# Projection jobs reordered so keys are stacked before the value product, operand parts handed to the DMA queue one at a time, and PE warm-up matmuls added

A Trainium2 kernel in raw Bass, reviewed for correctness before it was run.

## The reference

~~~python
import numpy as np
import jax
import jax.numpy as jnp
def _softmax(x, axis=-1):
    return jax.nn.softmax(x, axis=axis)
def _gelu(x):
    return jax.nn.gelu(x, approximate=True)
def _silu(x):
    return jax.nn.silu(x)
def _sigmoid(x):
    return jax.nn.sigmoid(x)
def _layernorm(x, axis=-1, eps=1e-05):
    m = jnp.mean(x, axis=axis, keepdims=True)
    v = jnp.var(x, axis=axis, keepdims=True)
    return (x - m) / jnp.sqrt(v + eps)
def _scatter_add(tgt, idx, src, axis=0):
    return tgt.at[idx].add(src)
def _segment_sum(src, seg, n):
    return jax.ops.segment_sum(src, seg, n)
kernel_name = 'mk_seq_preln_d1_jaxref_r8_2d3d94'
def setup_inputs(seed: int=0):
    np.random.seed(seed)
    _w = jnp.asarray
    def _L0_attn_setup():
        import jax, jax.numpy as jnp
        import numpy as np
        N_HEADS = 16
        ROPE_BASE = 10000.0
        def _rope_tables(seq_len, d_head, dtype):
            inv_freq = 1.0 / ROPE_BASE ** (jnp.arange(0, d_head, 2, dtype=jnp.float32) / d_head)
            t = jnp.arange(seq_len, dtype=jnp.float32)
            freqs = t[:, None] * inv_freq[None, :]
            return (jnp.cos(freqs).astype(dtype), jnp.sin(freqs).astype(dtype))
        def _apply_rope(x, cos, sin):
            half = x.shape[-1] // 2
            x1, x2 = (x[..., :half], x[..., half:])
            return jnp.concatenate([x1 * cos - x2 * sin, x2 * cos + x1 * sin], axis=-1)
        key = jax.random.key(seed)
        k1, k2, k3 = jax.random.split(key, 3)
        d_model = 128
        x = jax.random.normal(k1, (2, 256, d_model), dtype=jnp.float32)
        w_qkv = jax.random.normal(k2, (d_model, 3 * d_model), dtype=jnp.float32) * d_model ** (-0.5)
        w_out = jax.random.normal(k3, (d_model, d_model), dtype=jnp.float32) * d_model ** (-0.5)
        return {'x': x, 'w_qkv': w_qkv, 'w_out': w_out}
    _L0_attn_in = _L0_attn_setup()
    def _L0_ffn_setup():
        import jax, jax.numpy as jnp
        import numpy as np
        B, S, D = (8, 512, 128)
        E, R, K = (6, 16, 2)
        key = jax.random.key(seed)
        ks = jax.random.split(key, 9)
        sc = 0.02
        return {'x': jax.random.normal(ks[0], (B, S, D), jnp.float32), 'base_W': jax.random.normal(ks[1], (D, D), jnp.float32) * sc, 'base_b': jax.random.normal(ks[2], (D,), jnp.float32) * sc, 'shared_A': jax.random.normal(ks[3], (R, D), jnp.float32) * sc, 'shared_B': jax.random.normal(ks[4], (D, R), jnp.float32) * sc, 'routed_A': jax.random.normal(ks[5], (E, R, D), jnp.float32) * sc, 'routed_B': jax.random.normal(ks[6], (E, D, R), jnp.float32) * sc, 'router_W': jax.random.normal(ks[7], (E, D), jnp.float32) * sc, 'router_b': jax.random.normal(ks[8], (E,), jnp.float32) * sc}
    _L0_ffn_in = _L0_ffn_setup()
    _d = {'L0_attn_x': _L0_attn_in['x'], 'L0_attn_w_qkv': _L0_attn_in['w_qkv'], 'L0_attn_w_out': _L0_attn_in['w_out'], 'L0_ffn_base_W': _L0_ffn_in['base_W'], 'L0_ffn_base_b': _L0_ffn_in['base_b'], 'L0_ffn_shared_A': _L0_ffn_in['shared_A'], 'L0_ffn_shared_B': _L0_ffn_in['shared_B'], 'L0_ffn_routed_A': _L0_ffn_in['routed_A'], 'L0_ffn_routed_B': _L0_ffn_in['routed_B'], 'L0_ffn_router_W': _L0_ffn_in['router_W'], 'L0_ffn_router_b': _L0_ffn_in['router_b']}
    _x0 = _d['L0_attn_x']
    _d['L0_attn_x'] = jax.random.normal(jax.random.fold_in(jax.random.key(seed), 1), (1, 2048, 128), dtype=_x0.dtype)
    del _x0
    return _d
def reference(L0_attn_x, L0_attn_w_qkv, L0_attn_w_out, L0_ffn_base_W, L0_ffn_base_b, L0_ffn_shared_A, L0_ffn_shared_B, L0_ffn_routed_A, L0_ffn_routed_B, L0_ffn_router_W, L0_ffn_router_b):
    def _L0_attn_ref(x, w_qkv, w_out):
        import jax, jax.numpy as jnp
        import numpy as np
        N_HEADS = 16
        ROPE_BASE = 10000.0
        def _rope_tables(seq_len, d_head, dtype):
            inv_freq = 1.0 / ROPE_BASE ** (jnp.arange(0, d_head, 2, dtype=jnp.float32) / d_head)
            t = jnp.arange(seq_len, dtype=jnp.float32)
            freqs = t[:, None] * inv_freq[None, :]
            return (jnp.cos(freqs).astype(dtype), jnp.sin(freqs).astype(dtype))
        def _apply_rope(x, cos, sin):
            half = x.shape[-1] // 2
            x1, x2 = (x[..., :half], x[..., half:])
            return jnp.concatenate([x1 * cos - x2 * sin, x2 * cos + x1 * sin], axis=-1)
        B, S, D = x.shape
        H = N_HEADS
        dh = D // H
        scale = dh ** (-0.5)
        qkv = x @ w_qkv
        q, k, v = jnp.split(qkv, 3, axis=-1)
        def to_heads(t):
            return t.reshape(B, S, H, dh).transpose(0, 2, 1, 3)
        q, k, v = (to_heads(q), to_heads(k), to_heads(v))
        cos, sin = _rope_tables(S, dh, x.dtype)
        q = _apply_rope(q, cos, sin)
        k = _apply_rope(k, cos, sin)
        scores = jnp.einsum('bhqd,bhkd->bhqk', q, k) * scale
        causal = jnp.tril(jnp.ones((S, S), dtype=bool))
        scores = jnp.where(causal, scores, jnp.finfo(scores.dtype).min)
        attn = jax.nn.softmax(scores, axis=-1)
        out = jnp.einsum('bhqk,bhkd->bhqd', attn, v)
        out = out.transpose(0, 2, 1, 3).reshape(B, S, D)
        return out @ w_out
    def _L0_ffn_ref(x, base_W, base_b, shared_A, shared_B, routed_A, routed_B, router_W, router_b):
        import jax, jax.numpy as jnp
        import numpy as np
        B, S, D = (8, 512, 128)
        E, R, K = (6, 16, 2)
        base_out = jax.lax.stop_gradient(jnp.einsum('bsi,oi->bso', x, base_W) + base_b)
        shared_out = jnp.einsum('bsr,or->bso', jnp.einsum('bsi,ri->bsr', x, shared_A), shared_B)
        logits = jnp.einsum('bsi,ei->bse', x, router_W) + router_b
        gate = jax.nn.softmax(logits, axis=-1)
        topk_w, topk_i = jax.lax.top_k(gate, K)
        sparse_w = jnp.sum(jax.nn.one_hot(topk_i, E, dtype=gate.dtype) * topk_w[..., None], axis=-2)
        sparse_w = sparse_w / (jnp.sum(sparse_w, axis=-1, keepdims=True) + 1e-06)
        h = jnp.einsum('bsi,eri->bser', x, routed_A)
        routed_outs = jnp.einsum('bser,eor->bseo', h, routed_B)
        routed_out = jnp.einsum('bseo,bse->bso', routed_outs, sparse_w)
        return base_out + shared_out + routed_out
    x = L0_attn_x
    x = x + _L0_attn_ref(_layernorm(x, axis=-1), L0_attn_w_qkv, L0_attn_w_out)
    x = x + _L0_ffn_ref(_layernorm(x, axis=-1), L0_ffn_base_W, L0_ffn_base_b, L0_ffn_shared_A, L0_ffn_shared_B, L0_ffn_routed_A, L0_ffn_routed_B, L0_ffn_router_W, L0_ffn_router_b)
    return x
_drawn_inputs = setup_inputs
def setup_inputs(seed=0):
    import zlib
    import numpy as np
    out = dict(_drawn_inputs(seed))
    spreads = {}
    factors = {'L0_ffn_base_b': 2.956,
     'L0_ffn_shared_A': 3.329,
     'L0_ffn_shared_B': 3.351,
     'L0_ffn_routed_A': 4.586,
     'L0_ffn_routed_B': 4.614,
     'L0_ffn_router_W': 5.675,
     'L0_ffn_router_b': 8.0}
    for name, (base, spread) in spreads.items():
        noise = np.random.default_rng([zlib.crc32(name.encode()), seed]).standard_normal(out[name].shape)
        drawn = base * np.exp(spread * noise) if base else spread * noise
        out[name] = jnp.asarray(drawn.astype(out[name].dtype))
    for name, factor in factors.items():
        out[name] = (out[name] * factor).astype(out[name].dtype)
    return out
~~~

## The kernel before

This version passed the check below.

~~~python
from contextlib import ExitStack
import concourse.bass as bass
import numpy as np
from concourse import mybir
F32 = mybir.dt.float32
BF16 = mybir.dt.bfloat16
I32 = mybir.dt.int32
ALU = mybir.AluOpType
ACT = mybir.ActivationFunctionType
AX = mybir.AxisListType
P = 128
S = 2048
D = 128
H = 16
DH = D // H
NP = H // 2
CH = 512
NC = S // CH
TC = CH // P
NT = S // P
GH = 4
NG = H // GH
E, R = 6, 16
RD = R + E * R
SCALE = DH ** -0.5
EPS = 1e-5
BOUND = 60.0
MASKED = -3.0e38
ONE_ONE = float(np.array([0x3F803F80], np.uint32).view(np.float32)[0])
SLOTS = ((0, 0), (0, 1), (1, 0), (1, 1), (0, 2), (2, 0))
SHIFT = 2 * DH * len(SLOTS)
SHIFT_ROWS = 3
ROWS = SHIFT + 2 * SHIFT_ROWS
NS = 3
NPB = 7
LAG = 5
def plan():
    units, blocks = [], []
    for c in range(NC):
        for g in range(NG):
            work = [("full", kt) for kt in range(4 * c + 1)] + [("ends", 4 * c + 1), ("mid", 4 * c + 2)]
            for n, (kind, kt) in enumerate(work):
                diagonal = kt >= 4 * c
                mine = []
                for pair in ((0, 1),) if kind == "mid" else ((0,), (1,)):
                    mine.append(len(units))
                    units.append(dict(c=c, g=g, kind=kind, kt=kt, pairs=pair, diagonal=diagonal, block=len(blocks)))
                blocks.append(dict(c=c, g=g, kind=kind, kt=kt, units=mine, first=n == 0,
                                   last=n == len(work) - 1, diagonal=diagonal))
    return units, blocks
UNITS, BLOCKS = plan()
MASKS_THROUGH = [sum(u["diagonal"] for u in UNITS[:n + 1]) for n in range(len(UNITS))]
FIRST_UNIT = [next(n for n, u in enumerate(UNITS) if u["c"] == c) for c in range(NC)]
def pieces(unit_kind):
    return {"full": [(0, 0, CH, 0)],
            "ends": [(0, P, CH - P, 0), (2, CH - P, P, CH - P)],
            "mid": [(0, 2 * P, 2 * P, 0)]}[unit_kind]
PROJECT = ("T", "K", "KS", "Q", "QS", "V", "B", "S")
NO_PRODUCT = ("S", "W")
FINISH = ("N0", "N1", "A", "O", "X", "R", "W", "U", "F")
ROOM = {"T": 1.2, "K": 1.4, "KS": 4.5, "Q": 1.4, "QS": 5.0, "V": 1.6, "B": 1.0, "S": 7.0,
        "N0": 1.6, "N1": 1.6, "A": 1.4, "O": 5.5, "X": 1.4, "R": 4.0, "W": 5.0, "U": 1.4, "F": 6.0}
def schedule():
    jobs = [(name, 0) for name in PROJECT[:-1]] + [("T", 1), ("S", 0), ("K", 1)]
    first, at = len(jobs), {}
    for c in range(NC):
        begin = FIRST_UNIT[c]
        end = FIRST_UNIT[c + 1] if c + 1 < NC else len(UNITS)
        at_unit = begin + (LAG + 2 if c else 0)
        ahead = [(name, c + 1) for name in PROJECT[2 if c == 0 else 0:]] if c + 1 < NC else []
        behind = [(name, c - 1) for name in FINISH] if c else []
        spare = (end - begin) - 14 - sum(ROOM[name] for name, _ in ahead + behind)
        more = max(0.0, spare) / max(1, len(ahead + behind)) if c else 0.0
        for job in ahead + behind:
            at.setdefault(min(int(at_unit), end - 1), []).append(len(jobs))
            at_unit += ROOM[job[0]] + (more if job in behind else 0.0)
            jobs.append(job)
    tail = list(range(len(jobs), len(jobs) + len(FINISH)))
    jobs += [(name, NC - 1) for name in FINISH]
    return jobs, first, at, tail
JOBS, FIRST_JOBS, JOBS_AT, TAIL_JOBS = schedule()
JOB = {job: n for n, job in enumerate(JOBS)}
PRODUCTS = [sum(name not in NO_PRODUCT for name, _ in JOBS[:n + 1]) for n in range(len(JOBS))]
def build(nc, x, w_qkv, rope_c, rope_s, w_out, w_down, w_up, w_base, router_b, ident, head_sum,
          pick_sums, own_rows, lower, future, out):
    x_t = x.rearrange("(n p) d -> p n d", p=P)
    out_t = out.rearrange("(n p) d -> p n d", p=P)
    with ExitStack() as ctx:
        def sb(name, shape, dt=F32):
            return ctx.enter_context(nc.sbuf_tensor(name, shape, dt))
        def sem(name):
            return ctx.enter_context(nc.semaphore(name))
        wqkv = sb("wqkv", [P, 5, D])
        wout = sb("wout", [P, D])
        wdown = sb("wdown", [P, RD + E])
        wup = sb("wup", [RD + 1, D])
        wbase = sb("wbase", [P, D])
        rbias = sb("rbias", [P, E])
        idf = sb("idf", [P, P])
        idb = sb("idb", [P, P], BF16)
        hsum = sb("hsum", [P, H])
        pick = sb("pick", [P, GH * (DH + 1)])
        own = sb("own", [P, 2])
        low = sb("low", [P, E, E])
        fut = sb("fut", [P, P])
        futb = sb("futb", [P, P], BF16)
        cosT = sb("cosT", [P, 2, CH])
        sinT = sb("sinT", [P, 2, CH])
        xs = sb("xs", [P, NT, D])
        kst = sb("kst", [P, H, S], BF16)
        kpair = sb("kpair", [P, NP, CH], BF16)
        qst = sb("qst", [P, NP, S], BF16)
        va = sb("va", [P, NT, H, DH + 1])
        pbuf = sb("pbuf", [P, NPB, 2 * CH])
        oT = sb("oT", [P, 2, NG, CH])
        xn = sb("xn", [P, TC, D])
        xnT = sb("xnT", [P, CH])
        rot = sb("rot", [P, 2, CH])
        rest = sb("rest", [P, 2, CH])
        parts = sb("parts", [P, 2, 3, CH], BF16)
        stats = sb("stats", [P, TC, 6])
        mv = sb("mv", [P, TC, 2])
        var = sb("var", [P, TC])
        rstd = sb("rstd", [P, TC])
        sq = sb("sq", [P, TC])
        absmax = sb("absmax", [P, 2])
        kmax = sb("kmax", [P, 1])
        bnd = sb("bnd", [P, 1])
        bmax = sb("bmax", [1, 1])
        flag = sb("flag", [1, NC], I32)
        rec = sb("rec", [P, 2, H])
        att = sb("att", [P, TC, D])
        low_rank = sb("low_rank", [P, TC, P])
        lg = sb("lg", [P, TC, E])
        small = sb("small", [P, TC])
        chosen = sb("chosen", [P, TC])
        gate = sb("gate", [P, TC, E])
        above = sb("above", [P, TC, E, E])
        ties = sb("ties", [P, TC, E, E])
        rank = sb("rank", [P, TC, E])
        rmax = sb("rmax", [P, TC, H])
        mparts = sb("mparts", [P, TC, 2, SHIFT_ROWS, NP])
        mrest = sb("mrest", [P, TC, H])
        mbf = sb("mbf", [P, TC, H], BF16)
        mrow = sb("mrow", [2 * SHIFT_ROWS * NP, CH], BF16)
        ps = ctx.enter_context(nc.psum_tensor("ps", [P, NS, 2, CH], F32))
        po = ctx.enter_context(nc.psum_tensor("po", [P, CH], F32))
        pm = ctx.enter_context(nc.psum_tensor("pm", [P, CH], F32))
        def bank(n):
            name, c = JOBS[n]
            if c == 0 and name in ("K", "KS", "Q", "QS", "V"):
                at = ("K", "KS", "Q", "QS", "V").index(name)
                return ps[:, at // 2, at % 2, :]
            if n == TAIL_JOBS[1]:
                return ps[:, 0, 0, :]
            if n == TAIL_JOBS[-1]:
                return ps[:, 1, 0, :]
            return pm[:, :]
        def fed(n):
            if JOBS[n][1] == 0 and JOBS[n][0] in ("K", "KS", "Q", "QS", "V"):
                return 2
            if n == TAIL_JOBS[1]:
                return PRODUCTS[n - 1]
            return PRODUCTS[n]
        x_in = [sem(f"x_in{c}") for c in range(NC)]
        rope_in = [sem(f"rope_in{c}") for c in range(NC)]
        ident_in, qkv_in, const_in, ffn_in = sem("ident_in"), sem("qkv_in"), sem("const_in"), sem("ffn_in")
        zeroed = sem("zeroed")
        ones_set = sem("ones_set")
        vec = sem("vec")
        parts_ready = sem("parts_ready")
        keys_in = [sem(f"keys_in{c}") for c in range(NC)]
        queries_in = [sem(f"queries_in{c}") for c in range(NC)]
        keys_ready = sem("keys_ready")
        v_ready = sem("v_ready")
        flag_ready = sem("flag_ready")
        job_fed = sem("job_fed")
        job_full = sem("job_full")
        scores_ready = sem("scores_ready")
        exp_ready = sem("exp_ready")
        masked = sem("masked")
        block_done = sem("block_done")
        o_free = sem("o_free")
        logits_ready = sem("logits_ready")
        logits_exp = sem("logits_exp")
        y_ready = sem("y_ready")
        stored = sem("stored")
        max_scores = [sem(f"max_scores{c}") for c in range(NC)]
        max_taken = [sem(f"max_taken{c}") for c in range(NC)]
        max_vec = [sem(f"max_vec{c}") for c in range(NC)]
        max_rows = [sem(f"max_rows{c}") for c in range(NC)]
        max_stacked = [sem(f"max_stacked{c}") for c in range(NC)]
        block = ctx.enter_context(nc.Block())
        def at_flag(engine, c):
            engine.wait_ge(flag_ready, c + 1)
            return engine.value_load(flag[0:1, c:c + 1], min_val=0, max_val=1)
        @block.sync
        def _(sp):
            def load_chunk(c):
                cols = slice(c * CH, (c + 1) * CH)
                sp.dma_start(xs[:, c * TC:(c + 1) * TC, :], x_t[:, c * TC:(c + 1) * TC, :]).then_inc(x_in[c], 16)
                if c == 0:
                    sp.dma_start(idf[:, :], ident).then_inc(ident_in, 16)
                    sp.dma_start(wqkv[:, :, :], w_qkv).then_inc(qkv_in, 16)
                sp.dma_start(cosT[:, c % 2, :], rope_c[:, cols]).then_inc(rope_in[c], 16)
                sp.dma_start(sinT[:, c % 2, :], rope_s[:, cols]).then_inc(rope_in[c], 16)
            def stack(c):
                sp.wait_ge(parts_ready, 2 * c + 1)
                if c:
                    sp.wait_ge(keys_ready, c)
                for r, (part, _) in enumerate(SLOTS):
                    sp.dma_start(kpair[2 * r * DH:2 * (r + 1) * DH, :, :], parts[:, 0, part, :]).then_inc(keys_in[c], 16)
                sp.wait_ge(parts_ready, 2 * c + 2)
                for r, (_, part) in enumerate(SLOTS):
                    sp.dma_start(qst[2 * r * DH:2 * (r + 1) * DH, :, c * CH:(c + 1) * CH],
                                 parts[:, 1, part, :]).then_inc(queries_in[c], 16)
            def stack_maxima(c):
                with sp.If(at_flag(sp, c) > 0):
                    sp.wait_ge(max_rows[c], 1)
                    sp.dma_start(qst[SHIFT:SHIFT + 2 * SHIFT_ROWS, :, c * CH:(c + 1) * CH],
                                 mrow[:, :]).then_inc(max_stacked[c], 16)
                    sp.wait_ge(max_stacked[c], 16)
            def store(c):
                sp.wait_ge(y_ready, c + 1)
                sp.dma_start(out_t[:, c * TC:(c + 1) * TC, :], xs[:, c * TC:(c + 1) * TC, :]).then_inc(stored, 16)
            load_chunk(0)
            for dst, src in ((own, own_rows), (pick, pick_sums), (hsum, head_sum), (fut, future)):
                sp.dma_start(dst[:, :], src).then_inc(const_in, 16)
            sp.dma_start(low[:, :, :], lower).then_inc(const_in, 16)
            load_chunk(1)
            stack(0)
            for dst, src in ((wout, w_out), (wdown, w_down), (wup, w_up), (wbase, w_base), (rbias, router_b)):
                sp.dma_start(dst[:, :], src).then_inc(ffn_in, 16)
            stack_maxima(0)
            for c in range(1, NC):
                stack(c)
                if 2 <= c + 1 < NC:
                    load_chunk(c + 1)
                if c >= 2:
                    store(c - 2)
                stack_maxima(c)
            store(NC - 2)
            store(NC - 1)
            sp.wait_ge(stored, 16 * NC)
        @block.gpsimd
        def _(pool):
            nc.gpsimd.memset(qst[SHIFT:ROWS, :, :].bitcast(F32), 0.0).then_inc(zeroed, 1)
            for u, unit in enumerate(UNITS):
                if not unit["diagonal"]:
                    continue
                pool.wait_ge(exp_ready, u + 1)
                buf = pbuf[:, u % NPB, :]
                if unit["kind"] == "mid":
                    edges = [buf.rearrange("p (h q) -> p h q", h=4)[:, :, 0:P]]
                else:
                    heads = buf.rearrange("p (h q) -> p h q", h=2)
                    edges = [heads[:, :, place:place + P] for _, _, _, place in pieces(unit["kind"])]
                for edge in edges:
                    ins = nc.gpsimd.affine_select(out=edge, in_=edge, compare_op=ALU.is_ge, fill=0.0, base=0,
                                                  pattern=[[0, edge.shape[1]], [1, P]], channel_multiplier=-1)
                ins.then_inc(masked, 1)
        @block.scalar
        def _(act):
            for u, unit in enumerate(UNITS):
                act.wait_ge(scores_ready, u + 1)
                if u >= NPB:
                    act.wait_ge(block_done, UNITS[u - NPB]["block"] + 1)
                nc.scalar.activation(pbuf[:, u % NPB, :], ps[:, u % NS, :, :].rearrange("p b q -> p (b q)"),
                                     ACT.Exp, scale=SCALE).then_inc(exp_ready, 1)
                for n in JOBS_AT.get(u, ()):
                    if JOBS[n][0] == "R":
                        act.wait_ge(logits_ready, JOBS[n][1] + 1)
                        nc.scalar.activation(gate[:, :, :], lg[:, :, :], ACT.Exp).then_inc(logits_exp, 1)
            act.wait_ge(logits_ready, NC)
            nc.scalar.activation(gate[:, :, :], lg[:, :, :], ACT.Exp).then_inc(logits_exp, 1)
        @block.vector
        def _(dve):
            steps = [0]
            def then(ins):
                steps[0] += 1
                ins.then_inc(vec, 1)
                dve.wait_ge(vec, steps[0])
            def inverse_sqrt():
                then(nc.vector.tensor_scalar(var[:, :], mv[:, :, 1], EPS, None, ALU.add))
                then(nc.vector.tensor_scalar(rstd[:, :].bitcast(I32), var[:, :].bitcast(I32), -0.5, float(0x5F3759DF),
                                             ALU.mult, ALU.add))
                for _ in range(3):
                    then(nc.vector.tensor_tensor(sq[:, :], rstd[:, :], rstd[:, :], ALU.mult))
                    then(nc.vector.scalar_tensor_tensor(sq[:, :], sq[:, :], -0.5, var[:, :], ALU.mult, ALU.mult))
                    then(nc.vector.scalar_tensor_tensor(rstd[:, :], sq[:, :], 1.5, rstd[:, :], ALU.add, ALU.mult))
            def layernorm(src):
                for t in range(TC):
                    ins = nc.vector.bn_stats(stats[:, t, :], src(t))
                then(ins)
                for t in range(TC):
                    ins = nc.vector.bn_aggr(mv[:, t, :], stats[:, t, :])
                then(ins)
                inverse_sqrt()
                for t in range(TC):
                    ins = nc.vector.tensor_scalar(xn[:, t, :], src(t), mv[:, t, 0:1], rstd[:, t:t + 1],
                                                  ALU.subtract, ALU.mult)
                then(ins)
            def evacuate(block_index):
                b = BLOCKS[block_index]
                dve.wait_ge(block_done, block_index + 1)
                nc.vector.tensor_copy(oT[:, b["c"] % 2, b["g"], :], po[:, :]).then_inc(o_free, 1)
            def rotate(which, c, product, swapped):
                if not swapped:
                    dve.wait_ge(rope_in[c], 32)
                    then(nc.vector.tensor_tensor(rot[:, which, :], product, cosT[:, c % 2, :], ALU.mult))
                else:
                    then(nc.vector.tensor_tensor(rest[:, which, :], product, sinT[:, c % 2, :], ALU.mult))
                    then(nc.vector.tensor_tensor(rot[:, which, :], rot[:, which, :], rest[:, which, :], ALU.add))
            def split(which, c):
                if c:
                    dve.wait_ge(keys_in[c - 1], 16 * len(SLOTS))
                    dve.wait_ge(queries_in[c - 1], 16 * len(SLOTS))
                whole, left, part = rot[:, which, :], rest[:, which, :], parts[:, which, :, :]
                then(nc.vector.tensor_copy(part[:, 0, :], whole))
                then(nc.vector.tensor_tensor(left, whole, part[:, 0, :], ALU.subtract))
                then(nc.vector.tensor_copy(part[:, 1, :], left))
                nc.vector.tensor_tensor(part[:, 2, :], left, part[:, 1, :], ALU.subtract).then_inc(parts_ready, 1)
            def bound(c):
                then(nc.vector.tensor_reduce(absmax[:, :], rot[:, :, :], AX.X, ALU.max, apply_absolute_value=True))
                if c:
                    then(nc.vector.tensor_tensor(kmax[:, :], kmax[:, :], absmax[:, 0:1], ALU.max))
                else:
                    then(nc.vector.tensor_copy(kmax[:, :], absmax[:, 0:1]))
                then(nc.vector.tensor_tensor(bnd[:, :], absmax[:, 1:2], kmax[:, :], ALU.mult))
            def choose():
                shape = [P, TC, E, E]
                this, other = (gate[:, :, :].unsqueeze(3).broadcast_to(shape), gate[:, :, :].unsqueeze(2).broadcast_to(shape))
                per_token = small[:, :].unsqueeze(2).broadcast_to([P, TC, E])
                then(nc.vector.tensor_tensor(ties[:, :, :, :], other, this, ALU.is_equal))
                nc.vector.tensor_reduce(small[:, :], gate[:, :, :], AX.X, ALU.add)
                then(nc.vector.tensor_tensor(ties[:, :, :, :], ties[:, :, :, :],
                                             low[:, :, :].unsqueeze(1).broadcast_to(shape), ALU.mult))
                then(nc.vector.tensor_tensor(above[:, :, :, :], other, this, ALU.is_gt))
                then(nc.vector.tensor_tensor(above[:, :, :, :], above[:, :, :, :], ties[:, :, :, :], ALU.add))
                then(nc.vector.tensor_reduce(rank[:, :, :], above[:, :, :, :], AX.X, ALU.add))
                then(nc.vector.scalar_tensor_tensor(gate[:, :, :], rank[:, :, :], 1.5, gate[:, :, :], ALU.is_lt, ALU.mult))
                then(nc.vector.tensor_reduce(chosen[:, :], gate[:, :, :], AX.X, ALU.add))
                then(nc.vector.scalar_tensor_tensor(small[:, :], small[:, :], 1e-6, chosen[:, :], ALU.mult, ALU.add))
                then(nc.vector.reciprocal(small[:, :], small[:, :]))
                then(nc.vector.tensor_tensor(gate[:, :, :], gate[:, :, :], per_token, ALU.mult))
            def take(n):
                name, c = JOBS[n]
                if name not in NO_PRODUCT:
                    dve.wait_ge(job_full, PRODUCTS[n])
                tiles = slice(c * TC, (c + 1) * TC)
                product = bank(n)
                by_tile = product.rearrange("p (t d) -> p t d", t=TC)
                if name in ("T", "A", "X"):
                    then(nc.vector.tensor_copy(xnT[:, :], product))
                elif name in ("K", "KS", "Q", "QS"):
                    which = 0 if name[0] == "K" else 1
                    rotate(which, c, product, len(name) == 2)
                    if len(name) == 2:
                        split(which, c)
                    if name == "QS":
                        bound(c)
                elif name == "V":
                    nc.vector.tensor_copy(va[:, tiles, :, 0:DH],
                                          product.rearrange("p (t h d) -> p t h d", t=TC, h=H)).then_inc(v_ready, 1)
                    dve.wait_ge(v_ready, c + 1)
                elif name == "S":
                    dve.wait_ge(keys_in[c], 16 * len(SLOTS))
                    for e in range(2):
                        ins = nc.vector.tensor_scalar(kst[0:ROWS, e::2, c * CH:(c + 1) * CH], kpair[0:ROWS, :, :],
                                                      own[0:ROWS, e:e + 1], None, ALU.mult)
                    ins.then_inc(keys_ready, 1)
                elif name == "B":
                    then(nc.vector.tensor_reduce(bmax[:, :], product[0:1, 0:H], AX.X, ALU.max))
                    nc.vector.tensor_scalar(flag[0:1, c:c + 1], bmax[:, :], BOUND / SCALE, None,
                                            ALU.is_gt).then_inc(flag_ready, 1)
                elif name[0] == "N":
                    two = slice(2 * int(name[1]), 2 * int(name[1]) + 2)
                    heads = product[:, 0:2 * H * (DH + 1)].rearrange("p (t h d) -> p t h d", t=2, h=H)
                    then(nc.vector.reciprocal(rec[:, :, :], heads[:, :, :, DH]))
                    then(nc.vector.tensor_tensor(att[:, two, :].rearrange("p t (h d) -> p t h d", h=H),
                                                 heads[:, :, :, 0:DH],
                                                 rec[:, :, :].unsqueeze(3).broadcast_to([P, 2, H, DH]), ALU.mult))
                elif name == "O":
                    then(nc.vector.tensor_tensor(xs[:, tiles, :], by_tile, xs[:, tiles, :], ALU.add))
                    layernorm(lambda t: xs[:, c * TC + t, :])
                elif name == "R":
                    dve.wait_ge(ffn_in, 16 * 5)
                    nc.vector.tensor_copy(low_rank[:, :, 0:RD], by_tile[:, :, 0:RD])
                    then(nc.vector.tensor_tensor(lg[:, :, :], by_tile[:, :, RD:RD + E],
                                                 rbias[:, :].unsqueeze(1).broadcast_to([P, TC, E]), ALU.add))
                    then(nc.vector.tensor_reduce(small[:, :], lg[:, :, :], AX.X, ALU.max))
                    nc.vector.tensor_tensor(lg[:, :, :], lg[:, :, :], small[:, :].unsqueeze(2).broadcast_to([P, TC, E]),
                                            ALU.subtract).then_inc(logits_ready, 1)
                elif name == "W":
                    dve.wait_ge(logits_exp, c + 1)
                    choose()
                    routed = low_rank[:, :, R:RD].rearrange("p t (e r) -> p t e r", e=E)
                    then(nc.vector.tensor_tensor(routed, routed,
                                                 gate[:, :, :].unsqueeze(3).broadcast_to([P, TC, E, R]), ALU.mult))
                elif name == "U":
                    then(nc.vector.tensor_copy(att[0:RD + 1, :, :].rearrange("p t d -> p (t d)"), product[0:RD + 1, :]))
                elif name == "F":
                    nc.vector.tensor_tensor(xs[:, tiles, :], by_tile, xs[:, tiles, :], ALU.add).then_inc(y_ready, 1)
                    dve.wait_ge(y_ready, c + 1)
                if n + 1 < len(JOBS) and JOBS[n + 1][0] == "T":
                    normalise(JOBS[n + 1][1])
                if n + 1 < len(JOBS) and JOBS[n + 1][0] not in NO_PRODUCT:
                    nc.vector.engine_nop().then_inc(job_fed, 1)
            def normalise(c):
                dve.wait_ge(x_in[c], 16)
                layernorm(lambda t: xs[:, c * TC + t, :])
            def row_maxima(c):
                with dve.If(at_flag(dve, c) > 0):
                    for t in range(TC):
                        width = (c * TC + t + 1) * P
                        with dve.Fori(0, NP) as pair:
                            for e in range(2):
                                dve.wait_ge(max_scores[c], t * H + pair * 2 + (e + 1))
                                nc.vector.tensor_reduce(
                                    rmax[:, t, bass.ds(pair * 2 + e, 1)],
                                    ps[:, :, :, :].rearrange("p a b q -> p (a b q)")[:, 0:width],
                                    AX.X, ALU.max).then_inc(max_taken[c], 1)
                    dve.wait_ge(max_taken[c], TC * H)
                    n = [0]
                    def after(ins):
                        n[0] += 1
                        ins.then_inc(max_vec[c], 1)
                        dve.wait_ge(max_vec[c], n[0])
                    after(nc.vector.tensor_scalar(mrest[:, :, :], rmax[:, :, :], -1.0, None, ALU.mult))
                    by_half = mbf[:, :, :].rearrange("p t (n e) -> p t e n", e=2)
                    for part in range(SHIFT_ROWS):
                        after(nc.vector.tensor_copy(mbf[:, :, :], mrest[:, :, :]))
                        for t in range(TC):
                            after(nc.vector.tensor_copy(mparts[:, t, :, part, :], by_half[:, t, :, :]))
                        if part + 1 < SHIFT_ROWS:
                            after(nc.vector.tensor_tensor(mrest[:, :, :], mrest[:, :, :], mbf[:, :, :], ALU.subtract))
                    dve.wait_ge(max_scores[c], TC * H + 1)
                    nc.vector.tensor_copy(mrow[:, :], ps[0:2 * SHIFT_ROWS * NP, 0, 0, :]).then_inc(max_rows[c], 1)
                    dve.wait_ge(max_rows[c], 1)
                nc.vector.engine_nop()
            nc.vector.memset(po[:, :], 0.0).then_inc(ones_set, 1)
            nc.vector.memset(va[:, :, :, DH:DH + 1], 1.0).then_inc(ones_set, 1)
            nc.vector.memset(kpair[SHIFT:ROWS, :, :].bitcast(F32), ONE_ONE).then_inc(ones_set, 1)
            nc.vector.memset(low_rank[:, :, RD:P], 1.0).then_inc(ones_set, 1)
            normalise(0)
            nc.vector.engine_nop().then_inc(job_fed, 1)
            for n in range(FIRST_JOBS):
                take(n)
                if n == 0:
                    dve.wait_ge(ident_in, 16)
                    dve.wait_ge(const_in, 16 * 5)
                    nc.vector.tensor_copy(idb[:, :], idf[:, :]).then_inc(ones_set, 1)
                    nc.vector.tensor_copy(futb[:, :], fut[:, :]).then_inc(ones_set, 1)
            row_maxima(0)
            ends = {b["units"][-1] + LAG: n for n, b in enumerate(BLOCKS) if b["last"]}
            for u in range(len(UNITS)):
                if u in FIRST_UNIT[1:]:
                    row_maxima(FIRST_UNIT.index(u))
                if u in ends:
                    evacuate(ends[u])
                for n in JOBS_AT.get(u, ()):
                    take(n)
            evacuate(len(BLOCKS) - 1)
            for n in TAIL_JOBS:
                take(n)
        @block.tensor
        def _(pe):
            def scores(u):
                unit = UNITS[u]
                c, g, kt = unit["c"], unit["g"], unit["kt"]
                if u >= NS:
                    pe.wait_ge(exp_ready, u - NS + 1)
                per_pair = len(unit["pairs"])
                for at, pair in enumerate(unit["pairs"]):
                    for e in range(2):
                        head = g * GH + pair * 2 + e
                        for dk, q0, n, place in pieces(unit["kind"]):
                            bank = e if per_pair == 1 else at
                            place += 0 if per_pair == 1 else e * 2 * P
                            key = (kt + dk) * P
                            q = c * CH + q0
                            ins = nc.tensor.matmul(ps[:, u % NS, bank, place:place + n], kst[0:ROWS, head, key:key + P],
                                                   qst[0:ROWS, g * 2 + pair, q:q + n], start=True, stop=True)
                ins.then_inc(scores_ready, 1)
            def values(b):
                blk = BLOCKS[b]
                last_unit = blk["units"][-1]
                if blk["diagonal"]:
                    pe.wait_ge(masked, MASKS_THROUGH[last_unit])
                else:
                    pe.wait_ge(exp_ready, last_unit + 1)
                if blk["first"]:
                    pe.wait_ge(v_ready, blk["c"] + 1)
                    group = blk["c"] * NG + blk["g"]
                    if group:
                        pe.wait_ge(o_free, group)
                what = pieces(blk["kind"])
                for i, (dk, q0, n, place) in enumerate(what):
                    for j in range(GH):
                        head = blk["g"] * GH + j
                        if blk["kind"] == "mid":
                            buf, at = last_unit, j * 2 * P
                        else:
                            buf, at = blk["units"][j // 2], (j % 2) * CH + place
                        ins = nc.tensor.matmul(po[32 * j:32 * j + DH + 1, q0:q0 + n], va[:, blk["kt"] + dk, head, :],
                                               pbuf[:, buf % NPB, at:at + n], start=blk["first"],
                                               stop=blk["last"] and i + 1 == len(what), skip_group_check=True)
                ins.then_inc(block_done, 1)
            def base(product):
                for t in range(TC):
                    nc.tensor.matmul(product[:, t * P:(t + 1) * P], xnT[:, t * P:(t + 1) * P], wbase[:, :],
                                     start=t == 0, stop=False, skip_group_check=True)
            def job(n):
                name, c = JOBS[n]
                if name in NO_PRODUCT:
                    return
                pe.wait_ge(job_fed, fed(n))
                product = bank(n)
                tile = lambda t: slice(t * P, (t + 1) * P)
                if name in ("T", "A", "X"):
                    src = {"T": xn, "A": att, "X": xn}[name]
                    for t in range(TC):
                        ins = nc.tensor.transpose(product[:, tile(t)], src[:, t, :], idf[:, :])
                elif name in ("K", "KS", "Q", "QS"):
                    which = ("K", "KS", "Q", "QS").index(name)
                    ins = nc.tensor.matmul(product, wqkv[:, which, :], xnT[:, :], start=True, stop=True)
                elif name == "V":
                    for t in range(TC):
                        ins = nc.tensor.matmul(product[:, tile(t)], xnT[:, tile(t)], wqkv[:, 4, :], start=True, stop=True)
                elif name == "B":
                    pe.wait_ge(const_in, 16 * 5)
                    ins = nc.tensor.matmul(product[0:1, 0:H], bnd[:, :], hsum[:, :], start=True, stop=True)
                elif name[0] == "N":
                    pe.wait_ge(o_free, (c + 1) * NG)
                    width = GH * (DH + 1)
                    for i in range(2):
                        for g in range(NG):
                            at = (i * NG + g) * width
                            ins = nc.tensor.matmul(product[:, at:at + width], oT[:, c % 2, g, tile(2 * int(name[1]) + i)],
                                                   pick[:, :], start=True, stop=True)
                elif name == "O":
                    pe.wait_ge(ffn_in, 16 * 5)
                    for t in range(TC):
                        ins = nc.tensor.matmul(product[:, tile(t)], xnT[:, tile(t)], wout[:, :], start=True, stop=True)
                elif name == "R":
                    for t in range(TC):
                        ins = nc.tensor.matmul(product[:, t * P:t * P + RD + E], xnT[:, tile(t)], wdown[:, :],
                                               start=True, stop=True)
                    if n in TAIL_JOBS:
                        ins.then_inc(job_full, 1)
                        base(bank(TAIL_JOBS[-1]))
                        return
                elif name == "U":
                    for t in range(TC):
                        ins = nc.tensor.transpose(product[0:RD + 1, tile(t)], low_rank[:, t, 0:RD + 1], idf[:, :])
                elif name == "F":
                    if n not in TAIL_JOBS:
                        base(product)
                    for t in range(TC):
                        ins = nc.tensor.matmul(product[:, tile(t)], att[0:RD + 1, t, :], wup[:, :], start=False, stop=True,
                                               skip_group_check=True)
                ins.then_inc(job_full, 1)
            def row_maxima(c):
                with pe.If(at_flag(pe, c) > 0):
                    if c:
                        pe.wait_ge(exp_ready, FIRST_UNIT[c])
                    for t in range(TC):
                        tile = c * TC + t
                        keys = (tile + 1) * P
                        with pe.Fori(0, NP) as pair:
                            for e in range(2):
                                if t == 0 and e == 0:
                                    with pe.If(pair > 0):
                                        pe.wait_ge(max_taken[c], pair * 2)
                                    pe.nop()
                                else:
                                    pe.wait_ge(max_taken[c], t * H + pair * 2 + e)
                                for k0 in range(0, keys, CH):
                                    n = min(CH, keys - k0)
                                    bank = k0 // CH
                                    edge = k0 + n == keys
                                    ins = nc.tensor.matmul(ps[:, bank // 2, bank % 2, 0:n],
                                                           qst[0:ROWS, bass.ds(pair, 1), tile * P:(tile + 1) * P],
                                                           kst[0:ROWS, bass.ds(pair * 2 + e, 1), k0:k0 + n],
                                                           start=True, stop=not edge, skip_group_check=True)
                                ins = nc.tensor.matmul(ps[:, bank // 2, bank % 2, n - P:n], idb[:, :], futb[:, :],
                                                       start=False, stop=True, skip_group_check=True)
                                ins.then_inc(max_scores[c], 1)
                    pe.wait_ge(max_taken[c], TC * H)
                    pe.wait_ge(max_vec[c], 1 + SHIFT_ROWS * (1 + TC) + SHIFT_ROWS - 1)
                    rows = 2 * SHIFT_ROWS * NP
                    for t in range(TC):
                        ins = nc.tensor.transpose(ps[0:rows, 0, 0, t * P:(t + 1) * P],
                                                  mparts[:, t, :, :, :].rearrange("p a b n -> p (a b n)"), idf[:, :])
                    ins.then_inc(max_scores[c], 1)
                    pe.wait_ge(max_stacked[c], 16)
                pe.nop()
            pe.wait_ge(ident_in, 16)
            pe.wait_ge(qkv_in, 16)
            for n in range(FIRST_JOBS):
                job(n)
            pe.wait_ge(ones_set, 6)
            pe.wait_ge(zeroed, 1)
            due = {}
            for b, blk in enumerate(BLOCKS):
                due.setdefault(blk["units"][-1] + LAG, []).append(b)
            for u in range(len(UNITS)):
                if u in FIRST_UNIT:
                    c = FIRST_UNIT.index(u)
                    pe.wait_ge(keys_ready, c + 1)
                    pe.wait_ge(queries_in[c], 16 * len(SLOTS))
                    row_maxima(c)
                scores(u)
                for b in due.get(u, ()):
                    values(b)
                for n in JOBS_AT.get(u, ()):
                    job(n)
            for u in range(len(UNITS), len(UNITS) + LAG):
                for b in due.get(u, ()):
                    values(b)
            for n in TAIL_JOBS:
                job(n)
def rope_tables(order):
    inv = (np.float32(1.0) / np.float32(10000.0) ** (np.arange(0, DH, 2, dtype=np.float32) / np.float32(DH))).astype(np.float32)
    angle = (np.arange(S, dtype=np.float32)[:, None] * inv[None, :]).astype(np.float32)
    half = DH // 2
    d = order % DH
    cos, sin = np.cos(angle), np.sin(angle)
    sign = np.where(d < half, -1.0, 1.0).astype(np.float32)
    return np.ascontiguousarray(cos[:, d % half].T), np.ascontiguousarray((sin[:, d % half] * sign).T)
def kernel(L0_attn_x, L0_attn_w_qkv, L0_attn_w_out, L0_ffn_base_W, L0_ffn_base_b, L0_ffn_shared_A,
           L0_ffn_shared_B, L0_ffn_routed_A, L0_ffn_routed_B, L0_ffn_router_W, L0_ffn_router_b):
    from concourse import bacc
    from concourse.bass_utils import run_bass_kernel_spmd
    e, d, n = np.meshgrid(np.arange(2), np.arange(DH), np.arange(NP), indexing="ij")
    order = ((2 * n + e) * DH + d).reshape(-1)
    swapped = ((2 * n + e) * DH + (d + DH // 2) % DH).reshape(-1)
    w = np.asarray(L0_attn_w_qkv)
    w_q, w_k, w_v = w[:, :D], w[:, D:2 * D], w[:, 2 * D:]
    cos, sin = rope_tables(order)
    arrays = {
        "x": np.asarray(L0_attn_x).reshape(S, D),
        "w_qkv": np.stack([w_k[:, order], w_k[:, swapped], w_q[:, order], w_q[:, swapped], w_v], axis=1),
        "rope_c": cos,
        "rope_s": sin,
        "w_out": np.asarray(L0_attn_w_out),
        "w_down": np.concatenate([np.asarray(L0_ffn_shared_A), np.asarray(L0_ffn_routed_A).reshape(E * R, D),
                                  np.asarray(L0_ffn_router_W)]).T,
        "w_up": np.concatenate([np.asarray(L0_ffn_shared_B).T,
                                np.asarray(L0_ffn_routed_B).transpose(0, 2, 1).reshape(E * R, D),
                                np.asarray(L0_ffn_base_b)[None, :]]),
        "w_base": np.asarray(L0_ffn_base_W).T,
        "router_b": np.broadcast_to(np.asarray(L0_ffn_router_b)[None, :], (P, E)),
        "ident": np.eye(P, dtype=np.float32),
        "head_sum": (order[:, None] // DH == np.arange(H)[None, :]).astype(np.float32),
        "pick_sums": np.eye(P, dtype=np.float32).reshape(P, GH, P // GH)[:, :, :DH + 1].reshape(P, -1),
        "own_rows": (np.concatenate([np.arange(SHIFT) // DH % 2, np.arange(P - SHIFT) // SHIFT_ROWS])[:, None]
                     == np.arange(2)[None, :]).astype(np.float32),
        "lower": np.broadcast_to(np.tril(np.ones((E, E), np.float32), -1)[None], (P, E, E)),
        "future": np.triu(np.full((P, P), MASKED, np.float32), 1),
    }
    arrays = {name: np.ascontiguousarray(a) for name, a in arrays.items()}
    nc = bacc.Bacc("TRN2", target_bir_lowering=False, num_devices=1)
    args = {name: nc.dram_tensor(f"{name}_dram", a.shape, F32, kind="ExternalInput").ap() for name, a in arrays.items()}
    out = nc.dram_tensor("out_dram", (S, D), F32, kind="ExternalOutput").ap()
    build(nc, **args, out=out)
    result = run_bass_kernel_spmd(nc, [{f"{name}_dram": a for name, a in arrays.items()}], core_ids=[0])
    return result.results[0]["out_dram"].reshape(1, S, D)
~~~

## The change

The change shortens the start-up and keeps the PE array clocked up. Each bf16 part of the split keys and queries now raises `parts_ready` on its own, so the sync queue can stack it while the next part is still being computed. `S` and `B` move ahead of `V`, so attention scores can start sooner and the `B` product overlaps the key masking on the vector engine. Dummy matmuls into a spare score bank run before the first job and between the tail jobs to hold the PE clock.

~~~diff
--- before.py
+++ after.py
@@ -30,8 +30,10 @@
 SLOTS = ((0, 0), (0, 1), (1, 0), (1, 1), (0, 2), (2, 0))
 SHIFT = 2 * DH * len(SLOTS)
 SHIFT_ROWS = 3
 ROWS = SHIFT + 2 * SHIFT_ROWS
+K_ORDER = sorted((part, slot) for slot, (part, _) in enumerate(SLOTS))
+Q_ORDER = sorted((part, slot) for slot, (_, part) in enumerate(SLOTS))
 NS = 3
 NPB = 7
 LAG = 5
 def plan():
@@ -54,21 +56,51 @@
 def pieces(unit_kind):
     return {"full": [(0, 0, CH, 0)],
             "ends": [(0, P, CH - P, 0), (2, CH - P, P, CH - P)],
             "mid": [(0, 2 * P, 2 * P, 0)]}[unit_kind]
-PROJECT = ("T", "K", "KS", "Q", "QS", "V", "B", "S")
+PROJECT = ("T", "K", "KS", "Q", "QS", "S", "B", "V")
+NO_PRODUCT = ("S", "W")
+FINISH = ("N0", "N1", "A", "O", "X", "R", "W", "U", "F")
+ROOM = {"T": 1.3, "K": 1.4, "KS": 4.6, "Q": 1.4, "QS": 4.0, "S": 3.6, "B": 1.2, "V": 7.0,
+        "N0": 1.6, "N1": 1.6, "A": 1.4, "O": 6.5, "X": 1.4, "R": 4.0, "W": 5.0, "U": 1.6, "F": 7.0}
+WARM = {"N0": 3, "A": 4, "O": 3, "X": 22, "R": 3, "U": 26, "F": 3}
+WARM_START = 14
+FIRST_AT = 4
+def plan():
+    units, blocks = [], []
+    for c in range(NC):
+        for g in range(NG):
+            work = [("full", kt) for kt in range(4 * c + 1)] + [("ends", 4 * c + 1), ("mid", 4 * c + 2)]
+            for n, (kind, kt) in enumerate(work):
+                diagonal = kt >= 4 * c
+                mine = []
+                for pair in ((0, 1),) if kind == "mid" else ((0,), (1,)):
+                    mine.append(len(units))
+                    units.append(dict(c=c, g=g, kind=kind, kt=kt, pairs=pair, diagonal=diagonal, block=len(blocks)))
+                blocks.append(dict(c=c, g=g, kind=kind, kt=kt, units=mine, first=n == 0,
+                                   last=n == len(work) - 1, diagonal=diagonal))
+    return units, blocks
+UNITS, BLOCKS = plan()
+MASKS_THROUGH = [sum(u["diagonal"] for u in UNITS[:n + 1]) for n in range(len(UNITS))]
+FIRST_UNIT = [next(n for n, u in enumerate(UNITS) if u["c"] == c) for c in range(NC)]
+def pieces(unit_kind):
+    return {"full": [(0, 0, CH, 0)],
+            "ends": [(0, P, CH - P, 0), (2, CH - P, P, CH - P)],
+            "mid": [(0, 2 * P, 2 * P, 0)]}[unit_kind]
+PROJECT = ("T", "K", "KS", "Q", "QS", "S", "B", "V")
 NO_PRODUCT = ("S", "W")
 FINISH = ("N0", "N1", "A", "O", "X", "R", "W", "U", "F")
 ROOM = {"T": 1.2, "K": 1.4, "KS": 4.5, "Q": 1.4, "QS": 5.0, "V": 1.6, "B": 1.0, "S": 7.0,
         "N0": 1.6, "N1": 1.6, "A": 1.4, "O": 5.5, "X": 1.4, "R": 4.0, "W": 5.0, "U": 1.4, "F": 6.0}
 def schedule():
-    jobs = [(name, 0) for name in PROJECT[:-1]] + [("T", 1), ("S", 0), ("K", 1)]
+    jobs = [(name, 0) for name in PROJECT]
     first, at = len(jobs), {}
+    at_unit = FIRST_AT
     for c in range(NC):
         begin = FIRST_UNIT[c]
         end = FIRST_UNIT[c + 1] if c + 1 < NC else len(UNITS)
-        at_unit = begin + (LAG + 2 if c else 0)
-        ahead = [(name, c + 1) for name in PROJECT[2 if c == 0 else 0:]] if c + 1 < NC else []
+        at_unit = max(at_unit, begin + (LAG + 2 if c else 0))
+        ahead = [(name, c + 1) for name in PROJECT] if c + 1 < NC else []
         behind = [(name, c - 1) for name in FINISH] if c else []
         spare = (end - begin) - 14 - sum(ROOM[name] for name, _ in ahead + behind)
         more = max(0.0, spare) / max(1, len(ahead + behind)) if c else 0.0
         for job in ahead + behind:
@@ -166,8 +198,9 @@
         rope_in = [sem(f"rope_in{c}") for c in range(NC)]
         ident_in, qkv_in, const_in, ffn_in = sem("ident_in"), sem("qkv_in"), sem("const_in"), sem("ffn_in")
         zeroed = sem("zeroed")
         ones_set = sem("ones_set")
+        warm_ready = sem("warm_ready")
         vec = sem("vec")
         parts_ready = sem("parts_ready")
         keys_in = [sem(f"keys_in{c}") for c in range(NC)]
         queries_in = [sem(f"queries_in{c}") for c in range(NC)]
@@ -204,15 +237,15 @@
                     sp.dma_start(wqkv[:, :, :], w_qkv).then_inc(qkv_in, 16)
                 sp.dma_start(cosT[:, c % 2, :], rope_c[:, cols]).then_inc(rope_in[c], 16)
                 sp.dma_start(sinT[:, c % 2, :], rope_s[:, cols]).then_inc(rope_in[c], 16)
             def stack(c):
-                sp.wait_ge(parts_ready, 2 * c + 1)
                 if c:
                     sp.wait_ge(keys_ready, c)
-                for r, (part, _) in enumerate(SLOTS):
+                for part, r in K_ORDER:
+                    sp.wait_ge(parts_ready, 6 * c + part + 1)
                     sp.dma_start(kpair[2 * r * DH:2 * (r + 1) * DH, :, :], parts[:, 0, part, :]).then_inc(keys_in[c], 16)
-                sp.wait_ge(parts_ready, 2 * c + 2)
-                for r, (_, part) in enumerate(SLOTS):
+                for part, r in Q_ORDER:
+                    sp.wait_ge(parts_ready, 6 * c + 3 + part + 1)
                     sp.dma_start(qst[2 * r * DH:2 * (r + 1) * DH, :, c * CH:(c + 1) * CH],
                                  parts[:, 1, part, :]).then_inc(queries_in[c], 16)
             def stack_maxima(c):
                 with sp.If(at_flag(sp, c) > 0):
@@ -315,11 +348,14 @@
                 if c:
                     dve.wait_ge(keys_in[c - 1], 16 * len(SLOTS))
                     dve.wait_ge(queries_in[c - 1], 16 * len(SLOTS))
                 whole, left, part = rot[:, which, :], rest[:, which, :], parts[:, which, :, :]
-                then(nc.vector.tensor_copy(part[:, 0, :], whole))
+                done = 6 * c + 3 * which
+                nc.vector.tensor_copy(part[:, 0, :], whole).then_inc(parts_ready, 1)
+                dve.wait_ge(parts_ready, done + 1)
                 then(nc.vector.tensor_tensor(left, whole, part[:, 0, :], ALU.subtract))
-                then(nc.vector.tensor_copy(part[:, 1, :], left))
+                nc.vector.tensor_copy(part[:, 1, :], left).then_inc(parts_ready, 1)
+                dve.wait_ge(parts_ready, done + 2)
                 nc.vector.tensor_tensor(part[:, 2, :], left, part[:, 1, :], ALU.subtract).then_inc(parts_ready, 1)
             def bound(c):
                 then(nc.vector.tensor_reduce(absmax[:, :], rot[:, :, :], AX.X, ALU.max, apply_absolute_value=True))
                 if c:
@@ -403,9 +439,9 @@
                     nc.vector.tensor_tensor(xs[:, tiles, :], by_tile, xs[:, tiles, :], ALU.add).then_inc(y_ready, 1)
                     dve.wait_ge(y_ready, c + 1)
                 if n + 1 < len(JOBS) and JOBS[n + 1][0] == "T":
                     normalise(JOBS[n + 1][1])
-                if n + 1 < len(JOBS) and JOBS[n + 1][0] not in NO_PRODUCT:
+                if n + 1 < len(JOBS) and name not in ("R", "S"):
                     nc.vector.engine_nop().then_inc(job_fed, 1)
             def normalise(c):
                 dve.wait_ge(x_in[c], 16)
                 layernorm(lambda t: xs[:, c * TC + t, :])
@@ -441,8 +477,9 @@
             nc.vector.memset(po[:, :], 0.0).then_inc(ones_set, 1)
             nc.vector.memset(va[:, :, :, DH:DH + 1], 1.0).then_inc(ones_set, 1)
             nc.vector.memset(kpair[SHIFT:ROWS, :, :].bitcast(F32), ONE_ONE).then_inc(ones_set, 1)
             nc.vector.memset(low_rank[:, :, RD:P], 1.0).then_inc(ones_set, 1)
+            nc.vector.memset(xnT[:, :], 0.0).then_inc(warm_ready, 1)
             normalise(0)
             nc.vector.engine_nop().then_inc(job_fed, 1)
             for n in range(FIRST_JOBS):
                 take(n)
@@ -594,8 +631,13 @@
                                                   mparts[:, t, :, :, :].rearrange("p a b n -> p (a b n)"), idf[:, :])
                     ins.then_inc(max_scores[c], 1)
                     pe.wait_ge(max_stacked[c], 16)
                 pe.nop()
+            def keep_warm(times, zeros):
+                for _ in range(times):
+                    nc.tensor.matmul(ps[:, NS - 1, 1, :], zeros[0:ROWS, 0:P], zeros[0:ROWS, 0:CH], start=True, stop=True)
+            pe.wait_ge(warm_ready, 1)
+            keep_warm(WARM_START, xnT[:, :].bitcast(BF16))
             pe.wait_ge(ident_in, 16)
             pe.wait_ge(qkv_in, 16)
             for n in range(FIRST_JOBS):
                 job(n)
@@ -618,8 +660,9 @@
             for u in range(len(UNITS), len(UNITS) + LAG):
                 for b in due.get(u, ()):
                     values(b)
             for n in TAIL_JOBS:
+                keep_warm(WARM.get(JOBS[n][0], 0), kst[:, 0, :])
                 job(n)
 def rope_tables(order):
     inv = (np.float32(1.0) / np.float32(10000.0) ** (np.arange(0, DH, 2, dtype=np.float32) / np.float32(DH))).astype(np.float32)
     angle = (np.arange(S, dtype=np.float32)[:, None] * inv[None, :]).astype(np.float32)
~~~

## The check

The check is the build for the chip, then a run in the instruction-level simulator with its race detector on. The run must end, and the outputs must be finite and agree with the reference within bounds. The ways it can end:

A. it passes
B. a data race: two accesses to the same memory (SBUF, PSUM or DRAM) that nothing orders, a PSUM bank conflict among them
C. a semaphore race: a wait that different increments can meet, or an increment or clear that is not ordered with a wait and can change what the wait sees
D. deadlock or hang: instructions wait on each other for ever, whether the build finds the cycle, the simulator stops, or the run times out
E. NaN or inf turns up in an output or on the way
F. wrong values: finite, but they differ from the reference by more than the check allows
G. a read of memory that was never written or still holds another tile's data, or an access out of bounds
H. the build refuses the kernel: no space, an operand or instruction that the hardware rules do not allow, or a check of the builder such as low-precision accumulation
I. the chip stops the program with an error

## The review, before the run

**Job counts.** `job_fed` now rises after every job except R, S and the last one.
- Chunk 0 starts at 1; T, K, KS, Q and QS raise it to 6, which is `PRODUCTS` for B. S adds nothing, B gives 7 and V gives 8.
- In FINISH, R is skipped and W feeds U. Counts match for every chunk.
- B may run during S. From DVE it needs only `bnd` and `pm`, and both are finished with by the waited steps of QS. Safe.

**Parts.** `split` adds three increments per call, with `done = 6 * c + 3 * which`.
- The sync engine waits `6 * c + part + 1` for K and three more for Q. Only DVE increments, in order.
- `K_ORDER` and `Q_ORDER` keep the slot as `r`, so the stacked rows do not move.
- Reuse of `parts` is held by `keys_in[c - 1]` and `queries_in[c - 1]` at 96. Reuse of `kpair` is held by `keys_ready`. Safe.

**Schedule.** The second ROOM wins, and the repeated `plan` is identical.
- PROJECT(1) falls on units 4 to 19. T(2) begins at unit 27, and F(0) is clipped to unit 71.
- `normalise(2)` follows V(1), and `load_chunk(2)` follows `stack(1)`, so `x_in[2]` arrives.
- Each engine takes jobs at the same unit in the same order. No cycle was found.

**Warm matmuls.**
- The first set reads `xnT` after `warm_ready`. The later overwrite by T(0) waits `job_full`, behind them on PE.
- They write `ps[:, 2, 1, :]`, which no first job uses.
- In the tail, the last `values` waits for `masked`, so every exp has finished reading `ps`. `kst[:, 0, :]` is written and finite. Safe.

**Score banks at start-up: least trust.** Chunk 0 borrows score banks for its products. `at // 2, at % 2` puts K, KS, Q, QS and V at `ps[0,0]`, `ps[0,1]`, `ps[1,0]`, `ps[1,1]` and `ps[2,0]`. DVE must have read each bank before PE writes scores there.
- `scores(u)` waits only `if u >= NS`, so units 0, 1 and 2 have no wait of their own.
- They rely on `pe.wait_ge(keys_ready, c + 1)`, `queries_in[0]` and `flag_ready` in `at_flag`.
- In the old order V preceded B and S, so `keys_ready` from S(0) proved that V's bank had been read.
- In the new order DVE runs S(0), B(0), then V(0). `keys_ready` and `flag_ready` are both raised before the V copy `nc.vector.tensor_copy(va[:, tiles, :, 0:DH], ...)` reads `ps[:, 2, 0, :]`.

PE issues V(0) straight after B(0), because `fed` returns 2. It then waits for the flag and issues units 0, 1 and 2. Unit 2 is an "ends" unit with one pair, so `bank = e`; its e = 0 matmuls cover columns 0 to 511 of `ps[:, 2, 0, :]`.

The first `v_ready` wait is in `values(0)` at unit 6. The first `JOBS_AT` entry is unit 4, and the first `exp_ready` wait is unit 3. `ones_set`, `zeroed` and `queries_in` all come from work that does not follow the V copy. Nothing orders that DVE read before the PE write.

By time the copy probably wins: about 660 ns, against four 512-column matmuls plus the flag load. The values could therefore come out right, but a detector that follows semaphores sees an unordered PSUM read and write. The Trainium skill's page "PSUM — Partial Sum Buffer" says a TensorE write meeting a VectorE read on one bank and quadrant is an error that the hardware does not arbitrate. Waiting for `v_ready` at 1 before unit 2 would close it.

**Numerics.** The arithmetic is unchanged; only the order moved.

Chances: A 9%, B 82%, C 2%, D 2%, E 1%, F 2%, G 1%, H 1%, I 0%.

Forecast: B

## The result

The version failed with a data race.

~~~text
PsumBankConflict: PSUM bank conflict (core 0): PE WRITE(ps) and the earlier DVE READ(ps) both use PSUM bank 4, partitions 0-31, and nothing orders them: the earlier instruction is DVE instruction #60 and engine PE is only synchronized with DVE instructions through #58. Two engines may not access one 2048-byte PSUM bank within the same 32-partition quadrant at the same time, reads included and whether or not their bytes overlap (here partitions 0-127 on DVE and 0-127 on PE): the bank is one single-ported RAM per partition and the hardware does not arbitrate. On trn2 the NEFF runs to completion and NRT reports TRAINIUM_NC_ERROR_TYPE_PSUM_COLLISION (NRT_EXEC_COMPLETED_WITH_ERR, code 1004), a colliding read can return corrupted data and a colliding Activation or DVE write is mostly dropped; measured for every pairing of a PE write, an Activation read or write and a DVE read or write in one block, clean across quadrants and across banks. Order the two with a semaphore wait, or put them on different banks. (neuron-cc's scheduler fences such pairs, in a pass concourse does not run; Tile serializes the accesses to each PSUM bank.)
Prior Instruction I-1371 : DVE TensorCopy wait:S[job_full]>=7 out=[dt.float32@va_set:[[2304, 128], [9, 64], [1, 8]]] in=[dt.float32@ps_set+2048:[[3072, 128], [1, 512]]]  update:S[v_ready]++1
Current Instruction I-2992 :  PE Matmult out=[dt.float32@ps_set+2048:[[3072, 128], [1, 384]]] in=[dt.bfloat16@qst_set+128:[[16384, 102], [1, 384]], dt.bfloat16@kst_set+128:[[32768, 102], [1, 128]]] start_tensor_calc=True stop_tensor_calc=True tile_size=(128, 128) tile_position=(0, 0) 
~~~

## The repair

A later version passed the same check. Against the failing version:

~~~diff
--- before.py
+++ after.py
@@ -65,32 +65,6 @@
 WARM = {"N0": 3, "A": 4, "O": 3, "X": 22, "R": 3, "U": 26, "F": 3}
 WARM_START = 14
 FIRST_AT = 4
-def plan():
-    units, blocks = [], []
-    for c in range(NC):
-        for g in range(NG):
-            work = [("full", kt) for kt in range(4 * c + 1)] + [("ends", 4 * c + 1), ("mid", 4 * c + 2)]
-            for n, (kind, kt) in enumerate(work):
-                diagonal = kt >= 4 * c
-                mine = []
-                for pair in ((0, 1),) if kind == "mid" else ((0,), (1,)):
-                    mine.append(len(units))
-                    units.append(dict(c=c, g=g, kind=kind, kt=kt, pairs=pair, diagonal=diagonal, block=len(blocks)))
-                blocks.append(dict(c=c, g=g, kind=kind, kt=kt, units=mine, first=n == 0,
-                                   last=n == len(work) - 1, diagonal=diagonal))
-    return units, blocks
-UNITS, BLOCKS = plan()
-MASKS_THROUGH = [sum(u["diagonal"] for u in UNITS[:n + 1]) for n in range(len(UNITS))]
-FIRST_UNIT = [next(n for n, u in enumerate(UNITS) if u["c"] == c) for c in range(NC)]
-def pieces(unit_kind):
-    return {"full": [(0, 0, CH, 0)],
-            "ends": [(0, P, CH - P, 0), (2, CH - P, P, CH - P)],
-            "mid": [(0, 2 * P, 2 * P, 0)]}[unit_kind]
-PROJECT = ("T", "K", "KS", "Q", "QS", "S", "B", "V")
-NO_PRODUCT = ("S", "W")
-FINISH = ("N0", "N1", "A", "O", "X", "R", "W", "U", "F")
-ROOM = {"T": 1.2, "K": 1.4, "KS": 4.5, "Q": 1.4, "QS": 5.0, "V": 1.6, "B": 1.0, "S": 7.0,
-        "N0": 1.6, "N1": 1.6, "A": 1.4, "O": 5.5, "X": 1.4, "R": 4.0, "W": 5.0, "U": 1.4, "F": 6.0}
 def schedule():
     jobs = [(name, 0) for name in PROJECT]
     first, at = len(jobs), {}
@@ -507,6 +481,8 @@
                 c, g, kt = unit["c"], unit["g"], unit["kt"]
                 if u >= NS:
                     pe.wait_ge(exp_ready, u - NS + 1)
+                elif u == NS - 1:
+                    pe.wait_ge(v_ready, 1)
                 per_pair = len(unit["pairs"])
                 for at, pair in enumerate(unit["pairs"]):
                     for e in range(2):
~~~

## Which parts matter

Each of these was run through the same check:

- only the part of the repair at lines 68 to 93 (from `def plan():`) of the failing version: failed with a data race, as before
- only the part of the repair at lines 510 to 510 (from `per_pair = len(unit["pairs"])`) of the failing version: passed the check

## Why

**The fault.** In chunk 0 the first jobs borrow score banks. `return ps[:, at // 2, at % 2, :]` puts V at `ps[:, 2, 0, :]`, which is PSUM bank 4. That is offset 2048 in a row of 3072, as the message prints. The vector engine empties it with `nc.vector.tensor_copy(va[:, tiles, :, 0:DH],` and raises `v_ready`. PE later uses the same bank for the scores of unit 2.

The change makes the order `PROJECT = ("T", "K", "KS", "Q", "QS", "S", "B", "V")` and runs all eight as the first jobs. The V copy now comes after the DVE instructions that raise `keys_ready` and `flag_ready`; `normalise(1)` and a `job_fed` nop follow it.

**How the message comes about.** Count DVE instructions from 1, leaving waits out:
- Five memsets make 5, `normalise(0)` adds 23 (to 28), and its nop is 29.
- T and its nop are 30 and 31, and the `idb` and `futb` copies are 32 and 33.
- K ends at 35, KS at 42, Q at 44 and QS at 54, nops included.
- S is 55 and 56, the last raising `keys_ready`.
- B is 57 and 58, the latter raising `flag_ready`, with its nop at 59.
- The V copy is 60.

This agrees with "DVE instruction #60" and "only synchronized with DVE instructions through #58".

On PE, the wait in B(0) is for `job_fed` 6, the nop at 54. V(0) waits only for 2. Before unit 0 PE waits for `keys_ready` (56) and reads the flag (58). Nothing it waits on before unit 2 is raised by 60 or a later DVE instruction.

`scores(u)` waits only under `if u >= NS:`, so units 0, 1 and 2 add nothing. Unit 2 is the pair-0 "ends" unit with `kt` 1. Its first matmul writes 384 columns from key 128 and query 128, matching the printed `[1, 384]`, `qst_set+128` and `kst_set+128`. The later waits that do cover the V copy are `job_fed` 8 in T(1) at unit 4, and `v_ready` in `values(0)` at unit 6. Both come too late.

The old order covered the bank without a wait written for it. V preceded B and S, so `flag_ready` and `keys_ready` both followed the V copy. T(1) and K(1) were also run by PE before the units.

**The repair.** The lines that cure it are `elif u == NS - 1:` and `pe.wait_ge(v_ready, 1)`. `v_ready` reaches 1 only when the V(0) copy completes, so PE writes the bank after the read. This is a real ordering, not a silenced check. It cannot deadlock: PE has already issued V(0), and nothing DVE waits on up to the V copy depends on the units.

Run alone, this part passed. The deletion of the duplicate definitions, run alone, failed with a data race as before. Its one effect is that the first `ROOM` holds, so the job spacing differs; T(1) still falls at unit 4, and the race is untouched.

**Not settled.** The message shows missing order, not an overlap in time. No run shows what values the failing version would have produced, or what the wait costs.

## On a chip

Yes, it could do harm: the Trainium skill's page "PSUM — Partial Sum Buffer" says a TensorE write that meets a VectorE access on one bank and quadrant is not arbitrated, ends with status 1004 and can return wrong data to the reader, here the `va` copy. Whether the two accesses would overlap in time on a chip is not shown by any run.

## The review in hindsight

The review named the fault and the letter. The deciding step was asking what each wait on PE proves about the V copy after the reorder: "`keys_ready` and `flag_ready` are both raised before the V copy". It also found that units 0, 1 and 2 have no wait of their own. It identified the e = 0 matmuls of unit 2 on `ps[:, 2, 0, :]`; the first of them and the V copy are the pair the tool reported. The wait it proposed, `v_ready` at 1 before unit 2, is the repair that passed alone.

It listed `keys_ready` as what had covered the bank in the old order. The flag read and the `job_fed` wait in T(1) covered it too; leaving these out did not affect the verdict. Its remark that the copy "probably wins" in time is an estimate, and no run bears on it. The parts it marked safe (`job_fed` counts, `parts_ready` thresholds, warm matmuls) all stood unchanged in the version with only the wait added, which passed.

## What to carry to other kernels

When jobs are reordered, list for each PSUM bank the wait that orders its last reader before its next writer, and check whether that wait was only a side effect of the old order. Look hardest at the first trips of a rotating buffer, where a guard such as `if u >= NS:` skips the wait while an earlier phase may still be reading the slot. A semaphore raised by an instruction says nothing about what its engine issues after that instruction, so moving an access past it removes the cover without touching any wait.
